# A change to a kernel

A Trainium2 kernel in raw Bass. Each change is traced through the code before it is run; then its result is given, and at the end why.

## The inputs

From the reference program:

~~~python
kernel_name = 'mk_macaron_d2_jaxref_r8_ed6a13'
~~~

The reference program's inputs, by name, type and shape:

~~~text
L0_attn_x: float32 [4, 256, 256]
L0_attn_Wq: float32 [2048, 256]
L0_attn_Wk: float32 [512, 256]
L0_attn_Wv: float32 [512, 256]
L0_attn_Wo: float32 [256, 2048]
L0_ffn_w_gate_up: float32 [2048, 256]
L0_ffn_w_down: float32 [256, 1024]
L1_attn_W_qkv: float32 [768, 256]
L1_attn_W_o: float32 [256, 256]
L1_ffn_gate_w: float32 [8, 256]
L1_ffn_w_gate: float32 [8, 256, 176]
L1_ffn_w_up: float32 [8, 256, 176]
L1_ffn_w_down: float32 [8, 176, 256]
L1_ffn_sw_gate: float32 [256, 704]
L1_ffn_sw_up: float32 [256, 704]
L1_ffn_sw_down: float32 [704, 256]
L1_ffn_shared_gate_w: float32 [256, 1]
~~~

## The kernel

This version passes the check below. Parts that the changes do not touch are left out, as marked.

~~~python
import math
from contextlib import ExitStack
import concourse.bass as bass
from concourse import mybir
P = 128
D = 256
KD = D // P
NB = 4
S = 256
TOK = NB * S
TT = TOK // P
HALF = TOK // 2
TPH = HALF // P
UPH = 2
# ... lines 15 to 36 left out
SC1 = DH1 ** -0.5
VC1 = DH1 + 1
NG1 = H1
BLK1 = 3
EPS = 1e-5
SX = 2.0 ** 6
SW = 2.0 ** 10
SH = 2.0 ** 5
SQ = 2.0 ** 4
SP = 2.0 ** 10
A_N, B_N, C_N, D_N = GLU + D, 4 * D, GLU, D
F32, F16, BF16, I32 = mybir.dt.float32, mybir.dt.float16, mybir.dt.bfloat16, mybir.dt.int32
# ... lines 49 to 59 left out
def macaron(nc, x_in, wa_in, wb_in, wc_in, wd_in, wg_in, rope0_in, rope1_in, mask_in, idf_in,
# ... lines 61 to 63 left out
    with ctx:
        def sb(name, shape, dt):
            return ctx.enter_context(nc.sbuf_tensor(name, shape, dt))
        def sem(name):
            return ctx.enter_context(nc.semaphore(name))
# ... lines 69 to 73 left out
        WA16 = WA[:, 0:A_N * JF].bitcast(F16).rearrange("p (c s n) -> p c s n", c=JF, s=2)
        WB16 = WB[:, 0:B_N * JF].bitcast(F16).rearrange("p (h s n) -> p h s n", h=H0, s=2)
        WC16 = WC[:, 0:C_N * JS].bitcast(F16).rearrange("p (c s n) -> p c s n", c=JS, s=2)
        WE16 = WE[:, 0:G_N * E].bitcast(F16).rearrange("p (e k s n) -> p e k s n", e=E, k=2, s=2)
        WN = WB[:, D_N * 9:D_N * 9 + N_N * (E + 1)]
        WN16 = WN[0:KH, 0:N_N * E].bitcast(F16).rearrange("p (e k s n) -> p e k s n", e=E, k=2, s=2)
        WD16 = WB[:, 0:D_N * 8].bitcast(F16).rearrange("p (c s n) -> p c s n", c=8, s=2)
        WGR = sb("WGR", [P, KD, 16], F32)
        WGS = sb("WGS", [P, 2, KD, 16], F16)
        X = sb("X", [P, TT, D], F32)
        XT = sb("XT", [P, 2, KD, TOK], F16)
# ... lines 85 to 92 left out
        NK0 = 2 * KV0 * HALF
        KVR = sb("KVR", [P, NK0 + 2 * TT * KV0 * P], F16)
        KT0 = KVR[:, 0:NK0].rearrange("p (s g t) -> p s g t", s=2, g=KV0)
# ... lines 96 to 102 stand in the diff
        QT0 = ARENA[:, 2560:3584].bitcast(F16).rearrange("p (a s n) -> p a s n", a=2, s=2)
# ... lines 104 to 110 stand in the diff
        RE = ROUT[:, 576:832].rearrange("p (a t n) -> p a t n", a=4, t=TPH)
        EQ = ROUT[:, 832:896].rearrange("p (k t e) -> p k t e", k=2, t=TPH)
        EX = ROUT[:, 896:960].rearrange("p (k t e) -> p k t e", k=2, t=TPH)
# ... lines 114 to 123 left out
        MSK = sb("MSK", [P, TT, E], F16)
# ... lines 125 to 136 left out
        MB1 = sb("MB1", [P, 2, 4], BF16)
        R1 = sb("R1", [P, 2, 4], F32)
        VB1 = WA[:, 0:TT * H1 * VC1].bitcast(F16).rearrange("p (s t h n) -> p s t h n", s=2, t=TT, h=H1)
# ... lines 140 to 142 left out
        XTB = WA[:, 5900:6412].bitcast(F16).rearrange("p (a s k t) -> p a s k t", a=2, s=2, k=KD)
        HTB = WA[0:KH, 6412:6924].bitcast(F16).rearrange("p (a s k t) -> p a s k t", a=2, s=2, k=2)
# ... lines 145 to 147 left out
        ROPE0 = sb("ROPE0", [P, 2, S], F32)
        ROPE1 = sb("ROPE1", [P, 2, 2, DH1], F32)
        MASK = sb("MASK", [P, P], BF16)
        IDH = sb("IDH", [P, P], F16)
        IDB = sb("IDB", [P, P], BF16)
        IDF = sb("IDF", [P, P], F32)
        ZERO = sb("ZERO", [P, P], F16)
        SWT = sb("SWT", [P, 1], F32)
        LNSP = sb("LNSP", [P, 1], F32)
        LNSP2 = sb("LNSP2", [P, 1], F32)
        TRI = sb("TRI", [P, E, E], F32)
        ONES = sb("ONES", [P, 512], F16)
        LOW = sb("LOW", [P, P], F16)
        PS = ctx.enter_context(nc.psum_tensor("PS", [P, 8, 512], F32))
# ... lines 162 to 198 left out
        pv_done, ot_hi, ot_lo, proj_done = sem("pv_done"), sem("ot_hi"), sem("ot_lo"), sem("proj_done")
        kz_zero, ones_set = sem("kz_zero"), sem("ones_set")
        qk1_in, v1_in, v1_hi, v1_lo = sem("qk1_in"), sem("v1_in"), sem("v1_hi"), sem("v1_lo")
# ... lines 202 to 208 stand in the diff
            if not isinstance(count, int) or count > 0:
                eng.wait_ge(semaphore, count)
        TILES = [JF, JF, JS, JS]
        STEPS = [0, 2 * JF, 4 * JF, 4 * JF + 2 * JS, 4 * JF + 4 * JS]
        GLU_TURN, GLU_OF = [0, 2, 3, 6], [0, 2, 3, 5]
        Y_SCALE = [0.5 / (SH * SW), 1.0 / (SQ * SW), 0.5 / (SH * SW), 0.5 / (SH * SW), 1.0 / (SQ * SW),
# ... lines 215 to 224 left out
        def y_ready(eng, phase, u):
# ... lines 226 to 229 left out
            elif phase == 1:
# ... lines 231 to 298 left out
        def run_glu(eng, f, hf, step, side, parts=(0, 99)):
# ... lines 300 to 309 left out
            with eng.Fori(1, pairs) as pair:
# ... lines 311 to 318 left out
        def lagged(i, x, k, n):
            if isinstance(i, int) and not 0 <= 4 * i + x - k < 4 * n:
                return None
            return (i - 1 if x < k else i), (x - k) % 4
        P0, P1 = H0 // 2, H1 // 4
        N_CONST = 3
        def half_of(q, hf):
            return slice(hf * HALF, (hf + 1) * HALF)
        def odd_bank(hf):
            return 2 * (1 - hf)
# ... lines 329 to 336 stand in the diff
            return 2 * hf + i if i < 2 else 4 + i
        @block.sync
        def _(sp):
# ... lines 340 to 358 left out
            for table in XS:
                t3 = table.rearrange("(a p) d -> p a d", p=P)
                sp.dma_start(t3[:, :, 0:D + 1], ROUT[:, 0:D + 1].rearrange("p (o n) -> p o n", o=1)
                             .broadcast_to([P, ROWS // P, D + 1])).then_inc(dma_z, 16)
# ... lines 363 to 370 left out
            def expert_blocks(m):
# ... lines 372 to 374 left out
                for b in range(NBK):
                    g = NBK * m + b
                    row = sp.value_load(TBL[0:1, 1, b:b + 1], min_val=0, max_val=ROWS // P - 1)
                    after(sp, xb_turned, g - 2)
                    after(sp, dix_done, g - 2)
# ... lines 380 to 392 left out
        def _(pool):
            pl = nc.gpsimd
            pl.memset(ZERO[:, :], 0.0).then_inc(zeroed, 1)
            pl.memset(ONES[:, :], 1.0).then_inc(zeroed, 1)
            pl.memset(NHALF[:, :], -0.5).then_inc(zeroed, 1)
            pl.memset(LNSP[:, :], math.log(SP)).then_inc(zeroed, 1)
            pl.memset(SWT[:, :], SW).then_inc(zeroed, 1)
            pool.wait_ge(zeroed, 5)
            def turn(n, hf, units=range(UPH)):
                for u in (UPH * hf + i for i in units):
                    c = norm_count(n, u)
                    pool.wait_ge(bn_done, 2 * c + 2)
                    pl.tensor_scalar(RSTD[:, u, 0, :], MV[:, u, :, 1], SX ** -2, EPS * SX ** -2,
                                     ALU.mult, ALU.add).then_inc(var_scaled, 1)
                    pool.wait_ge(var_scaled, c + 1)
                    pl.tensor_tensor(RSTD[:, u, 1, :], RSTD[:, u, 0, :], NHALF[:, :],
                                     ALU.pow).then_inc(rstd_done, 1)
            def split(c, raw, hi, lo, back):
# ... lines 411 to 415 left out
                pl.tensor_tensor(r, r, by.broadcast_to(list(r.shape)), ALU.mult).then_inc(w_scaled, 1)
                pool.wait_ge(w_scaled, c + 1)
                pl.tensor_tensor(share(lo, 1), r, share(hi, 1), ALU.subtract).then_inc(w_lo_pool, 1)
            def glu_step(f, hf, j, a):
# ... lines 420 to 422 left out
                if low_on_pool(f, hf, j):
                    pool.wait_ge(hid_hi, st + 1)
                    r = rows(f, j)
                    pl.tensor_tensor(HH[r, a, 1, :], T3[r, :], HH[r, a, 0, :], ALU.subtract).then_inc(hid_lo, 1)
# ... lines 427 to 432 left out
            def scatter(n, hf, tiles=range(TPH)):
                m = ROUTED.index((n, hf)) // 2
                pool.wait_ge(dma_z, 64)
                pool.wait_ge(idx_done, ROUTED.index((n, hf)) + 1)
                for t in (TPH * hf + i for i in tiles):
                    for k in range(2):
                        pl.indirect_dma_start(XS[m], bass.IndirectOffsetOnAxis(ap=IDX[:, k, t:t + 1], axis=0),
                                              XN[:, t // 2, t % 2, :], None,
                                              bounds_check=ROWS - 1).then_inc(scattered[hf], 16)
            def results(m, b):
# ... lines 443 to 445 left out
                pl.indirect_dma_start(YT, bass.IndirectOffsetOnAxis(ap=DIX[:, b:b + 1], axis=0), YB[:, g % 3, :], None,
                                      bounds_check=2 * ROWS + 2 * TOK - 1).then_inc(yb_out[g % 3], 16)
            def prepare1(i):
# ... lines 449 to 451 left out
                k6 = KZ1.rearrange("p (h e) t -> p h e t", e=2)
                rows = slice(P // 2, P) if i % 2 == 0 else slice(0, P // 2)
                heads = slice(i // 2 * H1 // 4, (i // 2 + 1) * H1 // 4)
                pl.memset(k6[rows, heads, i % 2, :], 0.0).then_inc(kz_zero, 1)
                pool.wait_ge(kz_zero, i + 1)
                if i == 3:
                    pool.wait_ge(down_done, STEPS[2])
                    pl.memset(VB1[:, 0, :, :, DH1:], 1.0).then_inc(ones_set, 1)
                    pool.wait_ge(ones_set, 1)
                    pl.memset(VB1[:, 1, :, :, DH1:], 0.0).then_inc(ones_set, 1)
                    pool.wait_ge(ones_set, 2)
            def rope_sine(r, a):
                pool.wait_ge(rope_swap, 2 * r + 2)
                t2 = T2[:, a, :].rearrange("p (b t) -> p b t", b=2)
                pl.tensor_tensor(t2, t2, ROPE0[:, 1:2, :].broadcast_to([P, 2, S]), ALU.mult).then_inc(rope_sin, 1)
            def rope_add(r, a):
                pool.wait_ge(rope_cos, r + 1)
                pool.wait_ge(rope_sin, r + 1)
                pl.tensor_tensor(T1[:, a, :], T1[:, a, :], T2[:, a, :], ALU.add).then_inc(rope_sum, 1)
            def step0(hf, p, x):
                st, r = NS0 * hf + 4 * p + x, RU * hf + KV0 + 2 * p
                more, before = not (isinstance(p, int) and p == P0 - 1), not (isinstance(p, int) and p == 0)
                if x == 0 and before:
                    rope_add(r + 1, 1)
                if x == 2 and more:
# ... lines 477 to 480 left out
                pl.tensor_tensor(pr, pr, rs.broadcast_to([P, 2, S]), ALU.mult).then_inc(norm_done, 1)
                if x % 2 and more:
                    rope_sine(r + 2 + x // 2, x // 2)
            def attention0(hf, n, th):
                for i in range(KV0 + 2):
                    rope_sine(RU * hf + i, i % 2)
                    rope_add(RU * hf + i, i % 2)
                    if i == (4 if hf else 2):
                        turn(n, th)
                for x in range(4):
                    step0(hf, 0, x)
                with pool.Fori(1, P0 - 1) as p:
# ... lines 493 to 496 left out
            def rotated1(t, a):
                pool.wait_ge(rope1_mul, 3 * t + 3)
                pl.tensor_tensor(T1[:, a, :], T1[:, a, :], T2[:, a, :], ALU.add).then_inc(rope1_sum, 1)
            def qk1_low(t, a):
                pool.wait_ge(qk1_hi, 2 * t + 2)
                t4 = T1[:, a, :].rearrange("p (h o n) -> p h o n", o=1, n=DH1)
                q4 = QK1[:, a, 0:H1, :].rearrange("p h (c s n) -> p h c s n", c=2, s=2)
                k4 = QK1[:, a, H1:, :].rearrange("p h (s c n) -> p h s c n", c=2, s=2)
                pl.tensor_tensor(q4[:, :, :, 1, :], t4[:, 0:H1].broadcast_to([P, H1, 2, DH1]),
# ... lines 506 to 511 stand in the diff
            pl.memset(ROUT[:, 0:D + 1], 0.0).then_inc(rows_zero, 1)
            pl.iota(IOT[:, :], [[1, 32]], base=0, channel_multiplier=0).then_inc(iota_done, 1)
            pl.iota(IDP[:, :], [[2 * P, ROWS // P + TT]], base=0, channel_multiplier=2).then_inc(iota_done, 1)
# ... lines 515 to 522 left out
            scatter(3, 1)
# ... lines 524 to 528 left out
                if i % 6 == 5:
                    prepare1(i // 6)
            turn(4, 0)
# ... lines 532 to 544 stand in the diff
                results(1, b)
        @block.scalar
        def _(act):
            sc = nc.scalar
            act.dma_start(IDF[:, :], idf_in).then_inc(dma_id, 16)
            act.dma_start(WGR[:, :, :], wg_in).then_inc(dma_wg, 16)
            act.dma_start(T3[:, 0:P], mask_in).then_inc(dma_mask, 16)
            def split(c, raw, hi, lo, back):
                after(act, w_lo, c - back + 1)
                after(act, w_lo_pool, c - back + 1)
                sc.activation(hi, raw, ACT.Copy, scale=SW).then_inc(w_hi, 1)
            def turn_high(n, hf):
                for u in range(UPH * hf, UPH * hf + UPH):
                    act.wait_ge(turned, turn_count(n, u) + 1)
                    sc.activation(XT[:, 0, :, u * S:(u + 1) * S],
                                  PS[:, turn_bank(n, u), :].rearrange("p (k t) -> p k t", k=KD),
                                  ACT.Copy).then_inc(turned_hi, 1)
            def routing(n, hf):
                m = ROUTED.index((n, hf))
                act.wait_ge(route_diff, m + 1)
                sc.activation(RE[:, 1, :, 0:E], RE[:, 0, :, 0:E], ACT.Exp).then_inc(route_act, 1)
                sc.activation(RE[:, 1, :, E:GATES], RL[:, :, E:GATES], ACT.Tanh, scale=0.5).then_inc(route_act, 1)
            def glu_step(f, hf, j, a):
# ... lines 568 to 575 left out
                after(act, gated, st)
# ... lines 577 to 579 left out
                sc.activation(T1[r, 0, :], PS[r, GATE[a], :], ACT.Tanh, scale=0.5 / (SX * SW)).then_inc(tanh_done, 1)
                if last_tile(f, j):
                    sc.activation(T1[r, 1, :], PS[P // 2:, GATE[a], :], ACT.Copy).then_inc(up_done, 1)
# ... lines 583 to 585 left out
                after(act, down_done, st if isinstance(j, int) and j == 0 else st - 1)
                sc.activation(HH[r, a, 0, :], T3[r, :], ACT.Copy).then_inc(hid_hi, 1)
# ... lines 588 to 593 left out
            def rope_swapped(r, bank, a):
                act.wait_ge(rope_in, r + 1)
                after(act, rope_sum, r - 1)
                lo, hi = slice(0, P // 2), slice(P // 2, P)
                sc.activation(T2[lo, a, :], PS[hi, bank, :], ACT.Copy).then_inc(rope_swap, 1)
                sc.activation(T2[hi, a, :], PS[lo, bank, :], ACT.Copy).then_inc(rope_swap, 1)
            def rope_high(r, a, hi):
                act.wait_ge(rope_sum, r + 1)
                sc.activation(hi, T1[:, a, :], ACT.Copy).then_inc(rope_hi, 1)
            def step0(hf, p, x):
                st, r = NS0 * hf + 4 * p + x, RU * hf + KV0 + 2 * p
                more, before = not (isinstance(p, int) and p >= P0 - 1), not (isinstance(p, int) and p in (0, P0))
                if lagged(p, x, 2, P0):
                    act.wait_ge(pt_done, st - 1)
                    after(act, pv_done, st - 3)
                    bank = odd_bank(hf) + 1 if x % 2 else 6
                    sc.activation(PT0[:, x % 2, 0, :], PS[:, bank, :], ACT.Copy, scale=SP).then_inc(pt_hi, 1)
                if lagged(p, x, 0, P0):
                    act.wait_ge(shift_done, st + 1)
                    bank = odd_bank(hf) if x % 2 else 5
                    for qt in range(2):
                        sc.activation(PR0[:, x % 2, qt * S:(qt + 1) * S], PS[:, bank, qt * S:(qt + 1) * S],
                                      ACT.Exp, bias=ST[:, x % 2, 1, qt:qt + 1], scale=SC0 / SQ ** 2,
                                      accum_out=ST[:, x % 2, 2, qt:qt + 1]).then_inc(exp_done, 1)
                if lagged(p, x, 3, P0):
                    act.wait_ge(pv_done, st - 2)
                    sc.activation(OT0[:, 1 - x % 2, 0, :], PS[:, OB, 0:S], ACT.Copy, scale=1 / SP).then_inc(ot_hi, 1)
# ... lines 621 to 628 left out
            def attention0(hf, n, th):
                r = RU * hf
                def value_high(i):
                    t = TPH * hf + i
                    act.wait_ge(v_in, t + 1)
                    sc.activation(V0[:, 0, t, :], PS[:, value_bank(hf, i), :], ACT.Copy,
                                  scale=SQ / (SX * SW)).then_inc(v_hi, 1)
# ... lines 636 to 657 left out
                with act.Fori(1, P0 - 1) as p:
# ... lines 659 to 662 left out
            def values1_high(hf, i, t):
                act.wait_ge(v1_in, t + 1)
                sc.activation(VB1[:, 0, t, :, 0:DH1], PS[:, v_bank(hf, i), 0:D].rearrange("p (h n) -> p h n", n=DH1),
                              ACT.Copy, scale=SQ / (SX * SW)).then_inc(v1_hi, 1)
            def qk1_high(hf, t, a):
# ... lines 668 to 673 left out
                sc.activation(q4[:, :, :, 0, :], t4[:, 0:H1].broadcast_to([P, H1, 2, DH1]),
                              ACT.Copy).then_inc(qk1_hi, 1)
                sc.activation(k4[:, :, 0, :, :], t4[:, H1:].broadcast_to([P, H1, 2, DH1]),
                              ACT.Copy).then_inc(qk1_hi, 1)
            def copies1(hf, i, t):
                act.wait_ge(qk1_turned, t + 1)
                q = PS[:, TURN1B, :].bitcast(F16).rearrange("p (h t) -> p h t", t=P)
                k = PS[P // 2:, TURN1B + 1, :].bitcast(F16).rearrange("p (h t) -> p h t", t=P)
                sc.activation(QT1[:, :, ds(i * P, P)], q, ACT.Copy).then_inc(q1_copied, 1)
                act.wait_ge(k1_copied, t + 1)
                sc.activation(KZ1.rearrange("p (h e) t -> p h e t", e=2)[P // 2:, :, 1, ds(i * P, P)], k,
                              ACT.Copy).then_inc(q1_copied, 1)
            def expert_blocks(m):
                def tokens_high(b):
                    g = NBK * m + b
                    act.wait_ge(xb_turned, g + 1)
                    after(act, gu_done, g - 1)
                    sc.activation(XTB[:, g % 2, 0], PS[:, TXB, 0:2 * P].rearrange("p (k t) -> p k t", k=KD),
                                  ACT.Copy).then_inc(xtb_hi, 1)
                def gate_tanh(b):
                    g = NBK * m + b
                    act.wait_ge(gu_done, g + 1)
                    after(act, gu_gated, g - 1)
                    sc.activation(T1[:, g % 2, 0:I_EXP], PS[:, GUB[g % 2], 0:I_EXP], ACT.Tanh,
                                  scale=0.5 / (SX * SW)).then_inc(gu_tanh, 1)
                def result(b):
                    g = NBK * m + b
                    act.wait_ge(ye_done, g + 1)
                    after(act, yb_out[g % 3], 16 * slot_uses(g))
                    sc.activation(YB[:, g % 3, :], PS[:, YBK[g % 2], 0:D], ACT.Copy,
                                  scale=0.5 / (SH * SW)).then_inc(ye_copied, 1)
                def hidden_high(b):
                    g = NBK * m + b
                    act.wait_ge(he_turned, g + 1)
                    after(act, ye_done, g - 1)
                    sc.activation(HTB[:, g % 2, 0], PS[0:KH, THB, 0:2 * P].rearrange("p (k t) -> p k t", k=2),
                                  ACT.Copy).then_inc(htb_hi, 1)
                tokens_high(0)
                tokens_high(1)
                for i in range(NBK + 2):
# ... lines 714 to 719 left out
                    if i + 2 < NBK:
                        tokens_high(i + 2)
                    if m == 0 and 2 <= i < 18 and i % 2 == 0:
# ... lines 723 to 750 stand in the diff
                    qk1_high(1, TPH + i, i % 2)
                act.wait_ge(kz_zero, 4)
                for i in range(TPH):
# ... lines 754 to 772 left out
            sc.activation(LNSP2[:, :], LNSP[:, :], ACT.Tanh).then_inc(table, 1)
# ... lines 774 to 777 left out
            sc.activation(WGS[:, 0, :, :], WGR[:, :, :], ACT.Copy, scale=SW).then_inc(wg_hi, 1)
# ... lines 779 to 802 left out
        def _(dve):
            v = nc.vector
            def split(c, raw, hi, lo, back):
                dve.wait_ge(w_hi, c + 1)
                v.scalar_tensor_tensor(share(lo, 0), share(raw, 0), SW, share(hi, 0), ALU.mult,
                                       ALU.subtract).then_inc(w_lo, 1)
# ... lines 809 to 855 left out
            def turn_norm(n, hf, units=range(UPH)):
                if n == 4:
                    dve.wait_ge(scattered[hf], 16 * 2 * TPH)
                for u in (UPH * hf + i for i in units):
                    dve.wait_ge(rstd_done, norm_count(n, u) + 1)
                    for t in range(2):
                        v.tensor_scalar(XN[:, u, t, 0:D], X[:, 2 * u + t, :], MV[:, u, t, 0:1],
                                        RSTD[:, u, 1, t:t + 1], ALU.subtract, ALU.mult).then_inc(xn_done, 1)
            def turn_low(n, hf):
                for u in range(UPH * hf, UPH * hf + UPH):
                    dve.wait_ge(turned_hi, turn_count(n, u) + 1)
                    v.tensor_tensor(XT[:, 1, :, u * S:(u + 1) * S],
                                    PS[:, turn_bank(n, u), :].rearrange("p (k t) -> p k t", k=KD),
                                    XT[:, 0, :, u * S:(u + 1) * S], ALU.subtract).then_inc(turned_lo, 1)
# ... lines 870 to 876 left out
            def routing_ranks(n, hf):
# ... lines 878 to 886 left out
                v.tensor_tensor(RE[:, 0, :, 0:E], l, per_expert(m), ALU.subtract).then_inc(route_diff, 1)
# ... lines 888 to 947 left out
            def glu_step(f, hf, j, a):
# ... lines 949 to 959 left out
                scale = 0.5 * SH / (SX * SW) ** 2
# ... lines 961 to 968 left out
                if not low_on_pool(f, hf, j):
                    dve.wait_ge(hid_hi, st + 1)
                    v.tensor_tensor(HH[r, a, 1, :], T3[r, :], HH[r, a, 0, :], ALU.subtract).then_inc(hid_lo, 1)
# ... lines 972 to 998 left out
            def expert_blocks(m):
                def tokens_low(b):
                    g = NBK * m + b
                    dve.wait_ge(xtb_hi, g + 1)
                    v.tensor_tensor(XTB[:, g % 2, 1], PS[:, TXB, 0:2 * P].rearrange("p (k t) -> p k t", k=KD),
                                    XTB[:, g % 2, 0], ALU.subtract).then_inc(xtb_lo, 1)
# ... lines 1005 to 1014 left out
                def hidden_low(b):
                    g = NBK * m + b
                    dve.wait_ge(htb_hi, g + 1)
                    v.tensor_tensor(HTB[:, g % 2, 1], PS[0:KH, THB, 0:2 * P].rearrange("p (k t) -> p k t", k=2),
                                    HTB[:, g % 2, 0], ALU.subtract).then_inc(htb_lo, 1)
# ... lines 1020 to 1037 left out
            def rope_cosine(r, bank, a):
                dve.wait_ge(rope_swap, 2 * r + 2)
                after(dve, rope_lo, r - 1)
                v.tensor_tensor(T1[:, a, :].rearrange("p (b t) -> p b t", b=2),
                                PS[:, bank, :].rearrange("p (b t) -> p b t", b=2),
                                ROPE0[:, 0:1, :].broadcast_to([P, 2, S]), ALU.mult).then_inc(rope_cos, 1)
            def rope_low(r, a, lo, hi):
                dve.wait_ge(rope_hi, r + 1)
                v.tensor_tensor(lo, T1[:, a, :], hi, ALU.subtract).then_inc(rope_lo, 1)
            def step0(hf, p, x):
                st, r = NS0 * hf + 4 * p + x, RU * hf + KV0 + 2 * p
                more, before = not (isinstance(p, int) and p >= P0 - 1), not (isinstance(p, int) and p in (0, P0))
                if lagged(p, x, 0, P0):
                    dve.wait_ge(scores, st + 1)
                    bank = odd_bank(hf) if x % 2 else 5
# ... lines 1053 to 1065 left out
                if lagged(p, x, 2, P0):
                    dve.wait_ge(pt_hi, st - 1)
                    bank = odd_bank(hf) + 1 if x % 2 else 6
                    v.scalar_tensor_tensor(PT0[:, x % 2, 1, :], PS[:, bank, :], SP, PT0[:, x % 2, 0, :], ALU.mult,
                                           ALU.subtract).then_inc(pt_lo, 1)
# ... lines 1071 to 1073 left out
                if lagged(p, x, 3, P0):
                    dve.wait_ge(ot_hi, st - 2)
                    v.scalar_tensor_tensor(OT0[:, 1 - x % 2, 1, :], PS[:, OB, 0:S], 1 / SP, OT0[:, 1 - x % 2, 0, :],
                                           ALU.mult, ALU.subtract).then_inc(ot_lo, 1)
            def attention0(hf, n, th):
                r = RU * hf
                def value_low(i):
                    t = TPH * hf + i
                    dve.wait_ge(v_hi, t + 1)
                    v.scalar_tensor_tensor(V0[:, 1, t, :], PS[:, value_bank(hf, i), :], SQ / (SX * SW),
                                           V0[:, 0, t, :], ALU.mult, ALU.subtract).then_inc(v_lo, 1)
# ... lines 1085 to 1113 left out
                with dve.Fori(1, P0 - 1) as p:
# ... lines 1115 to 1118 left out
            def rotate1(hf, i, t):
# ... lines 1120 to 1124 left out
                v.tensor_tensor(T1[:, a, :].rearrange("p (h n) -> p h n", n=DH1), ps.rearrange("p (h n) -> p h n", n=DH1),
                                ROPE1[:, i % 2:i % 2 + 1, 0, :].broadcast_to([P, 2 * H1, DH1]),
                                ALU.mult).then_inc(rope1_mul, 1)
                for e in range(2):
                    v.tensor_tensor(t2[:, :, :, e], p2[:, :, :, 1 - e],
                                    sn[:, :, :, e].broadcast_to([P, 2 * H1, DH1 // 2]),
                                    ALU.mult).then_inc(rope1_mul, 1)
            def values1_low(hf, i, t):
                dve.wait_ge(v1_hi, t + 1)
                v.scalar_tensor_tensor(VB1[:, 1, t, :, 0:DH1],
                                       PS[:, v_bank(hf, i), 0:D].rearrange("p (h n) -> p h n", n=DH1),
                                       SQ / (SX * SW), VB1[:, 0, t, :, 0:DH1], ALU.mult,
                                       ALU.subtract).then_inc(v1_lo, 1)
            def copies1(hf, i, t):
                dve.wait_ge(qk1_turned, t + 1)
                k = PS[0:P // 2, TURN1B + 1, :].bitcast(F16).rearrange("p (h t) -> p h t", t=P)
                v.tensor_copy(KZ1.rearrange("p (h e) t -> p h e t", e=2)[0:P // 2, :, 0, ds(i * P, P)],
                              k).then_inc(k1_copied, 1)
            def step1(hf, p, q):
                g = NG1 * hf + 4 * p + q
# ... lines 1145 to 1170 stand in the diff
            def attention1():
                def half(hf):
                    for p in range(2):
                        for q in range(4):
                            step1(hf, p, q)
                            if (hf, p) == (0, 0) and q < 2:
                                turn_stats(4, 1, (q,))
                            if hf == 0 and p and q in (1, 3):
                                turn_norm(4, 1, (q // 2,))
                            if hf and (p, q) == (0, 0):
# ... lines 1181 to 1189 stand in the diff
                            turn_low(4, 1)
                def rotate(i):
                    dve.wait_ge(qk1_lo, 2 * (TPH + i) - 2)
                    rotate1(1, i, TPH + i)
                dve.wait_ge(kz_zero, 4)
                for i in range(TPH):
                    after(dve, qk1_lo, 2 * i - 2)
# ... lines 1197 to 1222 left out
            v.tensor_copy(IDH[:, :], IDF[:, :]).then_inc(narrowed, 1)
            v.tensor_copy(IDB[:, :], IDF[:, :]).then_inc(narrowed, 1)
# ... lines 1225 to 1228 left out
            v.tensor_copy(MASK[:, :], T3[:, 0:P]).then_inc(narrowed, 1)
# ... lines 1230 to 1233 left out
            v.scalar_tensor_tensor(WGS[:, 1, :, :], WGR[:, :, :], SW, WGS[:, 0, :, :], ALU.mult,
                                   ALU.subtract).then_inc(wg_lo, 1)
# ... lines 1236 to 1269 left out
        def _(pe):
            te = nc.tensor
            def product(dst, left, right, first=True, last=True):
                for n, (a, b) in enumerate(PASSES):
                    ins = te.matmul(dst, left(a), right(b), start=first and n == 0, stop=last and n == 2,
                                    skip_group_check=True)
                return ins
            def turn(n, hf):
                for u in range(UPH * hf, UPH * hf + UPH):
                    if n == 5:
                        pe.wait_ge(o1_done, NG1 * (hf + 1))
                    else:
                        pe.wait_ge(xn_done, 2 * norm_count(n, u) + 2)
                    for t in range(2):
                        for k in range(KD):
                            src = O1S[:, 2 * u + t, k * P:(k + 1) * P] if n == 5 else XN[:, u, t, k * P:(k + 1) * P]
                            ins = te.transpose(PS[:, turn_bank(n, u), k * S + t * P:k * S + (t + 1) * P], src, IDF[:, :])
                    ins.then_inc(turned, 1)
# ... lines 1288 to 1300 left out
            def prefix(n, hf):
# ... lines 1302 to 1305 left out
                te.matmul(out8[:, 0:TPH * E], LOW[:, :], mine.rearrange("p t e -> p (t e)"), start=True, stop=False,
                          skip_group_check=True)
# ... lines 1308 to 1431 left out
            def step0(hf, p, x):
                st, r = NS0 * hf + 4 * p + x, RU * hf + KV0 + 2 * p
                a = x % 2
                if lagged(p, x, 0, P0):
# ... lines 1436 to 1439 left out
                    bank = odd_bank(hf) if a else 5
                    for qt in range(2):
# ... lines 1442 to 1444 left out
                        if qt == 0:
                            te.matmul(PS[:, bank, P:S], IDB[:, :], MASK[:, :], start=False, stop=True,
                                      skip_group_check=True)
                    ins.then_inc(scores, 1)
                if lagged(p, x, 2, P0):
                    pe.wait_ge(norm_done, st - 1)
                    after(pe, pt_lo, st - 3)
                    bank = odd_bank(hf) + 1 if a else 6
# ... lines 1453 to 1466 left out
                if item := lagged(p, x, 4, P0):
                    pp, xx = item
# ... lines 1469 to 1475 left out
            def attention0(hf, n, th):
# ... lines 1477 to 1486 left out
                for i in range(KV0):
                    after(pe, rope_cos, r + i - 1)
# ... lines 1489 to 1494 left out
                    elif i == 0:
# ... lines 1496 to 1505 left out
                turn(n, th)
# ... lines 1507 to 1514 left out
                with pe.Fori(1, P0 - 1) as p:
# ... lines 1516 to 1530 left out
            def turn_qk(hf, t, a):
                pe.wait_ge(qk1_lo, 2 * t + 2)
                for x in range(H1):
                    src = QK1[:, a, :, :].rearrange("p h n -> p (h n)")[:, x * P:(x + 1) * P]
                    dst = PS[:, TURN1B + x // (H1 // 2), :].bitcast(F16)
# ... lines 1536 to 1593 stand in the diff
                        step1(hf, 0, q)
                        if q == 0 and hf:
                            prefix(6, 0)
                    with pe.Fori(1, P1 - 1) as p:
                        for q in range(4):
# ... lines 1599 to 1607 stand in the diff
                        pe.wait_ge(turned_lo, turn_count(5, u) + 1)
                        for t in range(2):
                            for k in range(KD):
# ... lines 1611 to 1624 left out
                for i in range(TPH):
                    after(pe, q1_copied, 2 * i)
# ... lines 1627 to 1630 left out
                        pe.wait_ge(v1_lo, i + 1)
                        values1(0, i + 2, i + 2)
                pe.wait_ge(q1_copied, 2 * TPH)
# ... lines 1634 to 1640 stand in the diff
                values1(1, 1, TPH + 1)
                output(0)
                turn_tile(0)
# ... lines 1644 to 1650 left out
                turn(6, 0)
                turn_tile(2)
                route_logits(6, 0)
# ... lines 1654 to 1660 stand in the diff
            def left_down(f, hf):
                return lambda: None, lambda: last_down(f, hf)
            def last_steps0():
# ... lines 1664 to 1666 left out
            def keep_busy(n):
                for _ in range(n):
                    te.matmul(PS[:, GATE[0], :], ZERO[:, :], ONES[:, :],
# ... lines 1670 to 1673 left out
            turn(0, 0)
# ... lines 1675 to 1686 left out
            turn(4, 0)
# ... lines 1688 to 1724 left out
def _tables(np):
    f = np.float32
    scale = f(SQ / (SX * SW))
# ... lines 1728 to 1761 left out
~~~

## The check

Each version is built for the chip and then run in the instruction-level simulator with its race detector on. The run must end, and the outputs must be finite and agree with the reference within bounds. A version can fail by a data race, a semaphore race, a deadlock, NaN or inf, wrong values, a read of memory that it has not written, or a refusal by the build. The simulator fills memory that was never written with NaN and refuses most reads of bytes that still belong to an earlier tile.

## Change 1, to the kernel above

~~~diff
--- before.py
+++ after.py
@@ -96,7 +96,7 @@
         V0 = KVR[:, NK0:].rearrange("p (s t n) -> p s t n", s=2, t=TT)
         KZ1 = KVR[:, 0:H1 * HALF].rearrange("p (h t) -> p h t", h=H1)
         QT1 = KVR[:, H1 * HALF:].rearrange("p (h t) -> p h t", t=HALF)
-        ARENA = sb("ARENA", [P, 3584], F32)
+        ARENA = sb("ARENA", [P, 4608], F32)
         PR0 = ARENA[:, 0:1024].rearrange("p (a n) -> p a n", a=2)
         PT0 = ARENA[:, 1024:2048].bitcast(F16).rearrange("p (a s n) -> p a s n", a=2, s=2)
         OT0 = ARENA[:, 2048:2560].bitcast(F16).rearrange("p (a s n) -> p a s n", a=2, s=2)
@@ -104,7 +104,7 @@
         HH = ARENA[:, 0:1024].bitcast(F16).rearrange("p (a s n) -> p a s n", a=2, s=2)
         QK1 = ARENA[:, 0:2048].bitcast(F16).rearrange("p (a h n) -> p a h n", a=2, h=2 * H1)
         PR1 = ARENA[:, 0:1536].rearrange("p (a n) -> p a n", a=2)
-        PT1 = ARENA[:, 1536:3072].bitcast(F16).rearrange("p (a s n) -> p a s n", a=2, s=2)
+        PT1 = ARENA[:, 1536:4608].bitcast(F16).rearrange("p (a s n) -> p a s n", a=4, s=2)
         ROUT = sb("ROUT", [P, 1536], F32)
         RC = ROUT[:, 0:512].rearrange("p (a t e f) -> p a t e f", a=2, t=TPH, e=E)
         RL = ROUT[:, 512:576].rearrange("p (t n) -> p t n", t=TPH)
@@ -202,7 +202,7 @@
         rope1_mul, rope1_sum, qk1_hi, qk1_lo = (sem(n) for n in ("rope1_mul", "rope1_sum", "qk1_hi", "qk1_lo"))
         qk1_turned, q1_copied, k1_copied = sem("qk1_turned"), sem("q1_copied"), sem("k1_copied")
         scores1, shift1_done, shifted1 = (sem(n) for n in ("scores1", "shift1_done", "shifted1"))
-        exp1_done, pt1_done, pt1_hi, pt1_lo = (sem(n) for n in ("exp1_done", "pt1_done", "pt1_hi", "pt1_lo"))
+        exp1_done, pt1_hi, pt1_lo = (sem(n) for n in ("exp1_done", "pt1_hi", "pt1_lo"))
         pv1_done, recip1_done, o1_done, proj1_done = (sem(n) for n in ("pv1_done", "recip1_done", "o1_done", "proj1_done"))
         block = ctx.enter_context(nc.Block())
         def after(eng, semaphore, count):
@@ -329,8 +329,8 @@
         QK1B, TURN1B = 4, 6
         def v_bank(hf, i):
             return 2 * hf + i % 2
-        def pt1_part(a, s, i):
-            return PT1[:, a, s, i * BLK1 * P:(i + 1) * BLK1 * P]
+        def exp_bank(a):
+            return 4 + 2 * a
         def up_bank(f, a):
             return UP + a
         def value_bank(hf, i):
@@ -506,6 +506,21 @@
                                  q4[:, :, :, 0, :], ALU.subtract).then_inc(qk1_lo, 1)
                 pl.tensor_tensor(k4[:, :, 1, :, :], t4[:, H1:].broadcast_to([P, H1, 2, DH1]),
                                  k4[:, :, 0, :, :], ALU.subtract).then_inc(qk1_lo, 1)
+            def step1(hf, p, q):
+                g = NG1 * hf + 4 * p + q
+                pool.wait_ge(exp1_done, g + 1)
+                pl.tensor_tensor(PT1[:, q, 1, :], PR1[:, q % 2, :], PT1[:, q, 0, :], ALU.subtract).then_inc(pt1_lo, 1)
+            def half1(hf):
+                for p in range(2):
+                    for q in range(4):
+                        step1(hf, p, q)
+                        if (hf, p) == (0, 0) and q < 2:
+                            turn(4, 1, (q,))
+                        if hf and p * 4 + q in (3, 5, 7):
+                            scatter(6, 0, ((p * 4 + q) // 2 - 1,))
+                with pool.Fori(2, P1) as p:
+                    for q in range(4):
+                        step1(hf, p, q)
             turn(0, 0)
             split(*split_a(0))
             split(*split_a(1))
@@ -532,13 +547,14 @@
             for i in range(TPH):
                 rotated1(i, i % 2)
                 qk1_low(i, i % 2)
-            turn(4, 1)
+            half1(0)
             for i in range(TPH):
                 rotated1(TPH + i, i % 2)
                 qk1_low(TPH + i, i % 2)
                 if i == 1:
                     turn(6, 0)
-            scatter(6, 0)
+            half1(1)
+            scatter(6, 0, (3,))
             run_glu(pool, 3, 0, glu_step, glu_side)
             scatter(6, 1)
             for b in range(NBK):
@@ -723,28 +739,25 @@
                         split(*split_d(i // 2 - 1))
             def step1(hf, p, q):
                 g = NG1 * hf + 4 * p + q
-                if lagged(p, q, 2, P1):
-                    after(act, pv1_done, g - 3)
-                    for i in range(2):
-                        act.wait_ge(pt1_done, 2 * g - 3 + i)
-                        sc.activation(pt1_part(q % 2, 0, i), PS[:, 6 + i, 0:BLK1 * P], ACT.Copy).then_inc(pt1_hi, 1)
-                if lagged(p, q, 0, P1):
-                    act.wait_ge(shifted1, g + 1)
-                    bank = 4 if q % 2 else 2 * hf
-                    sc.activation(PR1[:, q % 2, :].rearrange("p (b n) -> p b n", b=2),
-                                  PS[:, bank:bank + 2, 0:384], ACT.Exp, bias=LNSP[:, :],
-                                  scale=SC1 / SQ ** 2).then_inc(exp1_done, 1)
+                act.wait_ge(shifted1, g + 1)
+                bank = exp_bank(q % 2)
+                after(act, pv1_done, g - 3)
+                sc.activation(PT1[:, q, 0, :].rearrange("p (b n) -> p b n", b=2), PS[:, bank:bank + 2, 0:384], ACT.Exp,
+                              bias=LNSP[:, :], scale=SC1 / SQ ** 2).then_inc(pt1_hi, 1)
+                after(act, pt1_lo, g - 1)
+                sc.activation(PR1[:, q % 2, :].rearrange("p (b n) -> p b n", b=2), PS[:, bank:bank + 2, 0:384], ACT.Exp,
+                              bias=LNSP[:, :], scale=SC1 / SQ ** 2).then_inc(exp1_done, 1)
             def attention1():
                 def half(hf):
                     for q in range(4):
                         step1(hf, 0, q)
-                    with act.Fori(1, P1) as p:
+                    with act.Fori(1, P1 - 1) as p:
                         for q in range(4):
                             step1(hf, p, q)
-                    step1(hf, P1, 0)
+                    for q in range(4):
+                        step1(hf, P1 - 1, q)
                     if hf == 0:
                         turn_high(4, 1)
-                    step1(hf, P1, 1)
                     turn_high(5, hf)
                 def high(i):
                     values1_high(1, i, TPH + i)
@@ -1145,26 +1158,16 @@
                 a = q % 2
                 if lagged(p, q, 0, P1):
                     dve.wait_ge(scores1, g + 1)
-                    bank = 4 if a else 2 * hf
+                    bank = 2 * hf
                     for qt, cols in ((0, slice(0, P)), (1, slice(P, 3 * P))):
                         v.tensor_reduce(MB1[:, a, 2 * qt:2 * qt + 2], PS[:, bank:bank + 2, cols], AX.X, ALU.max,
                                         negate=True).then_inc(shift1_done, 1)
-                item, turned_item = lagged(p, q, 3, P1), lagged(p, q, 2, P1)
-                def low(i):
-                    dve.wait_ge(pt1_hi, 2 * g - 3 + i)
-                    v.tensor_tensor(pt1_part(a, 1, i), PS[:, 6 + i, 0:BLK1 * P], pt1_part(a, 0, i),
-                                    ALU.subtract).then_inc(pt1_lo, 1)
-                if turned_item:
-                    low(0)
-                if item:
+                if item := lagged(p, q, 3, P1):
                     b = 1 - a
                     o = PS[:, odd_bank(hf) + b, 0:128].rearrange("p (t n) -> p t n", t=4)
                     r1 = R1[:, b, :].rearrange("p (t n) -> p t n", n=1)
                     dve.wait_ge(pv1_done, g - 2)
                     v.reciprocal(r1, o[:, :, DH1:VC1]).then_inc(recip1_done, 1)
-                if turned_item:
-                    low(1)
-                if item:
                     dve.wait_ge(recip1_done, g - 2)
                     v.tensor_tensor(O1S[:, TPH * hf:TPH * hf + 4, ds((4 * item[0] + item[1]) * DH1, DH1)],
                                     o[:, :, 0:DH1], r1.broadcast_to([P, 4, DH1]), ALU.mult).then_inc(o1_done, 1)
@@ -1181,9 +1184,11 @@
                                 routing_slots(6, 0)
                             if hf and (p, q) == (1, 0):
                                 routing_weights(6, 0)
-                    with dve.Fori(2, P1) as p:
+                    with dve.Fori(2, P1 - 1) as p:
                         for q in range(4):
                             step1(hf, p, q)
+                    for q in range(4):
+                        step1(hf, P1 - 1, q)
                     for q in range(3):
                         step1(hf, P1, q)
                         if (hf, q) == (0, 0):
@@ -1536,58 +1541,67 @@
                     y = x % (H1 // 2)
                     ins = te.transpose(dst[:, y * P:(y + 1) * P], src, IDH[:, :])
                 ins.then_inc(qk1_turned, 1)
+            def diagonal(bank):
+                return PS[:, bank, 0:BLK1 * P].rearrange("p (b n) -> p b n", b=BLK1)[:, 0:BLK1:2, :]
+            def twice(x):
+                return x.rearrange("p (o n) -> p o n", o=1).broadcast_to([P, 2, P])
             def scores_of(hf, p, q):
-                bank = 4 if q % 2 else 2 * hf
-                after(pe, exp1_done, NG1 * hf + 4 * p + q - 1)
                 for i in range(2):
+                    bank = 2 * hf + i
                     for qt, c0 in ((0, 0), (1, P)):
-                        te.matmul(PS[:, bank + i, c0:c0 + (qt + 1) * P],
+                        te.matmul(PS[:, bank, c0:c0 + (qt + 1) * P],
                                   QT1[:, 2 * p + q // 2, i * S + qt * P:i * S + (qt + 1) * P],
                                   KZ1[:, 4 * p + q, i * S:i * S + (qt + 1) * P], start=qt == 0, stop=False,
                                   skip_group_check=True)
-                        ins = te.matmul(PS[:, bank + i, 2 * c0:2 * c0 + P], IDB[:, :], MASK[:, :], start=False,
-                                        stop=False, skip_group_check=True)
+                    ins = te.matmul(diagonal(bank), IDB[:, :], twice(MASK[:, :]), start=False, stop=True,
+                                    skip_group_check=True)
                 ins.then_inc(scores1, 1)
+            def turned_scores(hf, p, q):
+                after(pe, exp1_done, NG1 * hf + 4 * p + q - 1)
+                for i in range(2):
+                    bank = exp_bank(q % 2) + i
+                    for kt in range(2):
+                        te.matmul(PS[:, bank, 2 * kt * P:2 * P + kt * P],
+                                  KZ1[:, 4 * p + q, i * S + kt * P:i * S + (kt + 1) * P],
+                                  QT1[:, 2 * p + q // 2, i * S + kt * P:(i + 1) * S], start=kt == 0, stop=False,
+                                  skip_group_check=True)
+                    te.matmul(diagonal(bank), MASK[:, :], twice(IDB[:, :]), start=False, stop=False,
+                              skip_group_check=True)
             def step1(hf, p, q):
                 g = NG1 * hf + 4 * p + q
                 a = q % 2
-                bank = 4 if a else 2 * hf
-                if lagged(p, q, 2, P1):
-                    pe.wait_ge(exp1_done, g - 1)
+                if lagged(p, q, 0, P1):
+                    pe.wait_ge(shift1_done, 2 * g + 2)
                     for i in range(2):
-                        after(pe, pt1_lo, 2 * g - 5 + i)
-                        for j in range(BLK1):
-                            ins = te.transpose(PS[:, 6 + i, j * P:(j + 1) * P],
-                                               PR1[:, a, (BLK1 * i + j) * P:(BLK1 * i + j + 1) * P], IDF[:, :])
-                        ins.then_inc(pt1_done, 1)
-                if item := lagged(p, q, 3, P1):
-                    h, b = 4 * item[0] + item[1], 1 - a
-                    pe.wait_ge(pt1_lo, 2 * g - 4)
+                        bank = exp_bank(a) + i
+                        for qt in range(2):
+                            shift = MB1[:, a, 2 * qt + i:2 * qt + i + 1].broadcast_to([P, P])
+                            ins = te.matmul(PS[:, bank, qt * P:(1 + 2 * qt) * P], shift,
+                                            twice(IDB[:, :]) if qt else IDB[:, :], start=False, stop=qt == 1,
+                                            skip_group_check=True)
+                    ins.then_inc(shifted1, 1)
+                ahead = (p, q + 1) if q < 3 else (p + 1, 0)
+                more = lagged(ahead[0], ahead[1], 0, P1)
+                if more:
+                    scores_of(hf, *ahead)
+                if item := lagged(p, q, 2, P1):
+                    h, b = 4 * item[0] + item[1], a
+                    pe.wait_ge(pt1_lo, g - 1)
                     for i in range(2):
                         for qt in range(2):
                             for kt in range(qt + 1):
                                 blk = BLK1 * i + qt + kt
                                 c0 = (2 * i + qt) * 32
                                 ins = product(PS[:, odd_bank(hf) + b, c0:c0 + VC1],
-                                              lambda s: PT1[:, b, s, blk * P:(blk + 1) * P],
+                                              lambda s: PT1[:, item[1], s, blk * P:(blk + 1) * P],
                                               lambda s: VB1[:, s, TPH * hf + 2 * i + kt, h, :], kt == 0, kt == qt)
                     ins.then_inc(pv1_done, 1)
-                if lagged(p, q, 0, P1):
-                    pe.wait_ge(shift1_done, 2 * g + 2)
-                    for i in range(2):
-                        for qt, c0 in ((0, 0), (1, P)):
-                            n = (qt + 1) * P
-                            ins = te.matmul(PS[:, bank + i, c0:c0 + n], IDB[:, :],
-                                            MB1[:, a, 2 * qt + i:2 * qt + i + 1].broadcast_to([P, n]),
-                                            start=False, stop=qt == 1, skip_group_check=True)
-                    ins.then_inc(shifted1, 1)
-                if q < 3 and lagged(p, q, 0, P1):
-                    scores_of(hf, p, q + 1)
-                elif q == 3 and lagged(p + 1, 0, 0, P1):
-                    scores_of(hf, p + 1, 0)
+                if more:
+                    turned_scores(hf, *ahead)
             def attention1():
                 def half(hf):
                     scores_of(hf, 0, 0)
+                    turned_scores(hf, 0, 0)
                     for q in range(4):
                         if q == 3 and hf:
                             pe.wait_ge(idx_done, 3)
@@ -1599,9 +1613,9 @@
                             step1(hf, p, q)
                     for q in range(4):
                         step1(hf, P1 - 1, q)
-                    step1(hf, P1, 0)
                     if hf == 0:
                         turn(4, 1)
+                    step1(hf, P1, 0)
                     step1(hf, P1, 1)
                 def output(hf):
                     for u in range(UPH * hf, UPH * hf + UPH):
@@ -1634,7 +1648,6 @@
                 half(0)
                 pe.wait_ge(turned_lo, turn_count(4, 3) + 1)
                 queries_keys1(1, 0, TPH)
-                step1(0, P1, 2)
                 queries_keys1(1, 1, TPH + 1)
                 turn(5, 0)
                 values1(1, 0, TPH)
@@ -1654,7 +1667,6 @@
                 turn_tile(3)
                 pe.wait_ge(q1_copied, 2 * TT)
                 half(1)
-                step1(1, P1, 2)
                 turn(5, 1)
                 output(1)
             nothing = (lambda: None, lambda: None)
~~~

### Trace

1. The diff in order.
   - ARENA grows from 3584 to 4608 F32 columns. PT1 becomes columns 1536:4608 with a=4.
   - `pt1_done` is removed, and `pt1_part` gives way to `exp_bank(a)` = 4 or 6.
   - Pool gains `step1` (the low half, incrementing `pt1_lo`) and `half1`. `turn(4,1)` and `scatter(6,0)` are split over it.
   - ACT computes Exp twice, into PT1 hi (`pt1_hi`) and into PR1 (`exp1_done`).
   - DVE loses its `low` calls. Its score bank is always 2*hf. Its loop ends at P1-1, with that trip unrolled.
   - PE adds `diagonal`, `twice` and `turned_scores`. It reorders `step1`, moves PV from lag 3 to lag 2, drops the transposes, moves `turn(4,1)` ahead of `step1(hf,P1,0)`, and drops `step1(·,P1,2)`.

2. Sizes. QK1 and T1 imply DH1=16, H1=16, P1=4 and NG1=16. PT1 is 3072 F32 = 6144 F16 = 4·2·768, which fits the rearrange. The growth is 4 KiB per partition; most allocations are left out, so no SBUF total can be formed.

3. Is the transposed score right? `KZ1` is stationary and `QT1` moving, which gives [k, q]. kt=0 fills columns 0:256 and kt=1 fills 256:384. The blocks are (qt,kt) = (0,0), (1,0), (1,1), which match `blk = BLK1*i+qt+kt`. `start=kt==0` clears the bank's bits and kt=1 then overwrites fresh columns. The mask goes to blocks 0 and 2: MASK stationary against IDB gives MASK transposed. The values are right.

4. Is the shift right? Stationary `MB1[...]` broadcast to [P,P] against IDB gives shift[q] in every row. qt=0 covers 0:128. qt=1 covers 128:384 with IDB twice, and both of those blocks hold queries of qt=1. The index 2*qt+i matches the reduce output. Both operands are bf16 in SBUF and the output is 256 fp32 columns in one bank. The output is written flat and the moving side as 2 by 128, 256 elements each; the Trainium skill does not say that the forms must match.

5. Exp. hi is fp16 of exp(x+ln 1024), PR1 is the same in fp32, and Pool subtracts with SBUF operands only, so GpSimd never touches PSUM. The old code also scaled by LNSP, so the range is unchanged.

6. Buffers in a middle trip, g=6 (p=1, q=2, a=0).
   - PE waits `shift1_done` 14, shifts banks 4 and 5, and writes scores 7 into banks 0 and 1, whose DVE reads for g=6 that wait covers.
   - It then does PV of item 4, and `turned_scores` 7 into banks 6 and 7 after `exp1_done` 6 (item 5 read).
   - ACT writes PT1 slot 2 after `pv1_done` 3, so item 2 has been consumed. It writes PR1[0] after `pt1_lo` 5, so item 4 has been read.
   - Pool's lo write follows `exp1_done` 7, which carries the same PV order.
   These four reuses are closed by their waits.

7. MB1: DVE writes slot a for g after `scores1` g+1. PE issued those scores behind shift matmul g-1, and matmuls complete in program order, so shift g-2 has read its MB1.

8. PV output banks: PE writes `PS[:, odd_bank(hf)+b, c0:c0+VC1]` for item g-2 with b=a. DVE reads columns 0:128 of bank `odd_bank(hf) + 1 - a` for item g-3 at its step g. Item n and item n-2 share a bank. Does anything order DVE's read of item g-4, done at DVE step g-1, before PE's write of item g-2? For g ≤ 15, PE waits `shift1_done` 2g+2. The reduces of DVE step g follow step g-1's `o1` multiply on a strict FIFO queue, so the steady state is ordered.

9. The tail, g=16 (`step1(hf,P1,0)`). `lagged(4,0,0,4)` is None, so no shift wait runs. `lagged(4,0,2,4)` gives (3,2), item 14, into bank odd_bank+0. The only wait is `pe.wait_ge(pt1_lo, g - 1)`, 15.
   - The previous tenant is item 12, read by DVE at step 15, after that step's reduces.
   - In `step1`, PE's last wait on DVE was `shift1_done` 32 at g=15. Those reduces come before the reciprocal and multiply of item 12, so it does not cover them.

10. Can `pt1_lo` 15 bring the order indirectly? Pool item 14 waits `exp1_done` 15. ACT item 14 waits `shifted1` 15, `pv1_done` 11 and `pt1_lo` 13. `shifted1` 15 is PE at g=14, behind `shift1_done` 30, and those reduces follow only item 10's multiply. Pool's scatters inside `half1(1)` sit at `p * 4 + q` 3, 5 and 7. Nothing in the chain reaches `o1` of item 12.

11. How was this closed before? `pt1_lo` was incremented by DVE. Old PV of item 14 ran at g=17 and waited `2*g-4` = 30, which DVE's low(1) reached at step 16, after step 15's multiply of item 12. Moving `pt1_lo` to Pool removed that ordering, and PE has no `o1_done` wait here.

12. g=17: item 15 goes to bank odd_bank+1, whose item 13 DVE reads at step 16. PE waits `pt1_lo` 16, and the chain again ends at the reduces of DVE step 15. This pair is unordered too.

13. Does the moved `turn(4,1)` help in half 0? It waits on `xn_done`, and DVE issues that normalization at p=1, long before step 15. Half 1 has no turn there. So half 0 already shows the gap with the bytes fully overlapping: matmul writes of c0..c0+16 against DVE's reads in 0:128. The Trainium skill also calls engines meeting in one bank and quadrant a PSUM collision.

14. Remaining places. PV calls at P1 are q=0 and q=1, finishing items 14 and 15, and DVE's q=0..2 finish 13 to 15, so the counts reach 16 and `turn(5,0)` is released. DVE's trips 0,1 / 2 / 3 cover all p. QK1 reuse after half 0 overlaps PT1 slot 0, but ACT passes `turn_high(5, hf)` first, which depends on all of `o1_done`. `turn_bank` and the SBUF total are on left-out lines.

15. Weighing: values, counts and steady-state reuses hold. The fault found is the lost DVE-to-PE order on the PV accumulator banks at the last two items of the half, items 14 and 15. It follows from the semaphore graph on every schedule, even where timing usually separates the accesses. The forecast is a data race in PSUM, reported first in half 0.

Verdict before the run: it fails with a data race (chance of passing: 14 in 100).

### Result

The version failed with a data race.

~~~text
PsumBankConflict: PSUM bank conflict (core 0): PE WRITE(PS) and the earlier DVE READ(PS) both use PSUM bank 2, partitions 0-31, and nothing orders them: the earlier instruction is DVE instruction #1016 and engine PE is only synchronized with DVE instructions through #1014.
Prior Instruction I-5634 : DVE TensorTensor wait:S[recip1_done]>=13 out=[dt.float32@WA_set+2496:[[9216, 128], [256, 4], [1, 16]]] in=[dt.float32@PS_set+1024:[[4096, 128], [32, 4], [1, 16]], dt.float32@R1_set:[[8, 128], [1, 4], [0, 16]]] op=AluOpType.mult  update:S[o1_done]++1
Current Instruction I-12154 :  PE Matmult wait:S[pt1_lo]>=15 out=[dt.float32@PS_set+1024:[[4096, 128], [1, 17]]] in=[dt.float16@WA_set+238:[[18432, 128], [1, 17]], dt.float16@ARENA_set+6144:[[9216, 128], [1, 128]]] start_tensor_calc=True stop_tensor_calc=False tile_size=(128, 128) tile_position=(0, 0) 
~~~

## Trying a fix

Steps 9 to 12 found this fault. The DVE TensorTensor waiting `recip1_done`>=13 is item 12's multiply, #1016; the PE Matmult waiting `pt1_lo`>=15 is item 14's first PV in bank 2. PE needs `o1_done` g-3. Likely, the `idx_done` wait also belongs one step earlier, since PV now starts at q=2.

~~~diff
--- before.py
+++ after.py
@@ -1588,4 +1588,5 @@
                     h, b = 4 * item[0] + item[1], a
                     pe.wait_ge(pt1_lo, g - 1)
+                    after(pe, o1_done, g - 3)
                     for i in range(2):
                         for qt in range(2):
@@ -1604,5 +1605,5 @@
                     turned_scores(hf, 0, 0)
                     for q in range(4):
-                        if q == 3 and hf:
+                        if q == 2 and hf:
                             pe.wait_ge(idx_done, 3)
                         step1(hf, 0, q)
~~~

At g=16 the wait is `o1_done` 13, which is item 12's multiply; at g=17 it is 14. DVE makes count g-3 in its step g-1, which needs only scores and PV that PE issued by step g-2, so no cycle forms. The earlier `idx_done` wait needs DVE to get no further than q=2, as before. Left-out bank choices remain the risk. Chance of passing: 80 in 100.

The patched version passed the check.

The run confirms that the patched version passes, though it was not run on a chip. `after(pe, o1_done, g - 3)` cures the reported fault; where the shift wait runs, it repeats order already there. The move to `q == 2` guesses at left-out lines, since neither the bank that `prefix(6, 0)` writes nor its reader is printed. The need of that hunk is unproven. It gives up some freedom of PE before step 2.

## Why change 1 failed

The deciding rule is in both the message and the Trainium skill's PSUM page: two engines on one bank and quadrant need ordering. By that page an overlap on the chip raises PSUM_COLLISION and spoils reads, and a write that lands early replaces item 12's sums. Whether the two accesses overlap in time on a chip was not tested.

Before the change DVE's own increments of `pt1_lo`, behind the multiply in its queue, protected these lines.

The trace in hindsight. Steps 9 and 10 decided it: PE is covered only through the g=15 reduces, and Pool's chain adds nothing. Step 11's account of the old protection recounts correctly: 2·17−4 = 30.

The second pair, in step 12 (item 15 against item 13, `pt1_lo` 16), was not reported, as the run had stopped. The patched version covers it with `o1_done` 14.

Doubts on left-out lines in steps 2 and 14, the SBUF total and `turn_bank`, and the flat against 2-by-128 form in step 4, raised no objection in the run of the patched version. That settles nothing about the chip.

To carry over. When a semaphore's increment moves to another engine, list what the old engine's queue order also guaranteed, such as its reads of a reused PSUM bank. Recheck the pipeline's tail trips, where a conditional wait that covers the steady state is skipped.
